# A change to a kernel

A Trainium2 kernel in raw Bass. Each change is traced through the code before it is run; then its result is given, and at the end why.

## The inputs

From the reference program:

~~~python
kernel_name = 'mk_audio_tower_d2_tok_audfeat1024_r4_10583d'
~~~

The reference program's inputs, by name, type and shape:

~~~text
x: float32 [64, 64, 256]
L0_tok_W1: float32 [1024, 256]
L0_tok_b1: float32 [256]
L0_tok_W2: float32 [256, 256]
L0_tok_b2: float32 [256]
L0_attn_w_q: float32 [256, 256]
L0_attn_w_k: float32 [256, 256]
L0_attn_w_v: float32 [256, 256]
L0_attn_w_o: float32 [256, 256]
L0_ffn_w_gate: float32 [256, 8]
L0_ffn_w_expert: float32 [256, 256]
L0_ffn_b_expert: float32 [256]
L1_attn_phazor_real: float32 [256]
L1_attn_phazor_imag: float32 [256]
L1_attn_phazor_init_real: float32 [256]
L1_attn_phazor_init_imag: float32 [256]
L1_attn_last_conv_real: float32 [256]
L1_attn_last_conv_imag: float32 [256]
L1_ffn_Wg: float32 [256, 8]
L1_ffn_W1: float32 [8, 256, 512]
L1_ffn_W2: float32 [8, 256, 512]
L1_ffn_W3: float32 [8, 512, 256]
~~~

## The kernel

This version passes the check below. Parts that the changes do not touch are left out, as marked.

~~~python
from contextlib import ExitStack
import concourse.bass as bass
from concourse import mybir
F32 = mybir.dt.float32
BF16 = mybir.dt.bfloat16
I32 = mybir.dt.int32
ALU = mybir.AluOpType
ACT = mybir.ActivationFunctionType
AX = mybir.AxisListType.X
def audio_tower_kernel(
    nc, x, W1, b1, W2, b2, w_q, w_k, w_v, w_o, w_gate, w_expert, b_expert,
    ph_re, ph_im, pi_re, pi_im, lc_re, lc_im, Wg, M1, M2, M3, out,
):
    P = 128
    B, V, T_IN = x.shape
    DM = W1.shape[1]
    CH = DM // P
    STRIDE = 8
    L = T_IN // STRIDE
    NTOK = B * L
    TILES = NTOK // P
    TS = 4
    STEPS = TILES // TS
    SB = B // STEPS
    SN = TS * P
    BT = P // L
# ... lines 27 to 30 left out
    E = w_gate.shape[1]
# ... lines 32 to 36 left out
    MAGIC = 12582912.0
# ... lines 38 to 47 left out
    HALVED = [FULL + n for n, kind in enumerate(ORDER) if kind == "T"]
# ... lines 49 to 54 left out
    assert L == 32 and BT == TS and HD == 16 and STEPS == 4 and SLOTS % 2 == 0 and FULL % 2 == 1
# ... lines 56 to 60 left out
    with ExitStack() as ctx:
        def sb(name, shape, dt=F32):
            return ctx.enter_context(nc.sbuf_tensor(name, shape, dt))
        def sem(name):
            return ctx.enter_context(nc.semaphore(name))
# ... lines 66 to 87 left out
        b1c = sb("b1c", [P, CH])
# ... lines 89 to 95 left out
        wm = sb("wm", [P, 4])
        wmi = sb("wmi", [P, 4])
        wsum = sb("wsum", [P, 4])
        H = sb("H", [P, TILES, DM])
# ... lines 100 to 111 left out
        KT = sb("KT", [P, TS, DBLK, 64])
# ... lines 113 to 119 left out
        VX_W = BT * TS * NH * VW
        W1s = part(M1s, VX_W, STRIDE * DM).rearrange("p (r d) -> p r d", r=STRIDE)
        h1T = part(M1s, VX_W + STRIDE * DM, CH * SN).rearrange("p (c n) -> p c n", c=CH)
        xin = part(M3s, 0, 2 * SB * T_IN).rearrange("p (u b t) -> p u b t", u=2, b=SB)
        xr = part(M2s, 0, 2 * STRIDE * SN).rearrange("p (u r b l) -> p u r b l", u=2, r=STRIDE, b=SB)
        xin_r = xin.rearrange("p u b (l r) -> p u r b l", r=STRIDE)
        RH = 3
        Vx = part(M1s, 0, BT * TS * NH * VW).rearrange("p (b t h n) -> p b t h n", b=BT, t=TS, h=NH)
        xT = part(x1, 0, CH * SN).rearrange("p (c n) -> p c n", c=CH)
        wraw = part(KT, 0, 4 * CH * DM).rearrange("p (w n) -> p w n", w=4)
# ... lines 130 to 133 left out
        biases = part(N3, 0, 2 * DM).rearrange("p (a d) -> p a d", a=2)
# ... lines 135 to 173 left out
        sv = sb("sv", [P, 20, CH])
        CT = sb("CT", [P, CH, L + 1])
        ST = sb("ST", [P, CH, L + 1])
        Wr = sb("Wr", [P, CH, L])
        Wi = sb("Wi", [P, CH, L])
        tmpT = sb("tmpT", [P, 4, CH, L])
# ... lines 180 to 200 left out
        bank = [psum[:, i, :] for i in range(8)]
        def banks(i):
            return psum[:, i:i + 2, :].rearrange("p a b -> p (a b)")
        d_w1, d_x0, d_x1, d_w2, d_b, d_att = (
            sem(n) for n in "d_w1 d_x0 d_x1 d_w2 d_b d_att".split())
        d_we, d_vec, d_moe, d_m3, d_vp = (
            sem(n) for n in "d_we d_vec d_moe d_m3 d_vp".split())
        d_xs = [sem(f"d_xs{i}") for i in range(STEPS)]
        d_copied, d_fetch0, d_fetch1, d_deliver, d_zero = (
            sem(n) for n in "d_copied d_fetch0 d_fetch1 d_deliver d_zero".split())
        d_acc = [sem(f"d_acc{i}") for i in range(STEPS)]
        v_gate_table, v_gate_slot, p_gate_table = (
            sem(n) for n in "v_gate_table v_gate_slot p_gate_table".split())
        g_const, g_pow, g_input_im, g_turned, v_state_re, v_state_im = (
            sem(n) for n in "g_const g_pow g_input_im g_turned v_state_re v_state_im".split())
        g_decay = sem("g_decay")
        v_tile, v_dst, v_ssm_added = (sem(n) for n in "v_tile v_dst v_ssm_added".split())
        v_chain, v_ask, v_batch_in, v_xq_rows, v_batch_att, v_oq_rows = (
            sem(n) for n in "v_chain v_ask v_batch_in v_xq_rows v_batch_att v_oq_rows".split())
        v_att_added, v_norm2, v_scales, v_qk, v_less_max, v_probsT = (
            sem(n) for n in "v_att_added v_norm2 v_scales v_qk v_less_max v_probsT".split())
        v_att_rows, v_abs_sum, v_ternary, v_ssm_out, v_mask = (
            sem(n) for n in "v_att_rows v_abs_sum v_ternary v_ssm_out v_mask".split())
        v_mask2, v_slot_expert, v_exp, v_gated, v_gate_in = (
            sem(n) for n in "v_mask2 v_slot_expert v_exp v_gated v_gate_in".split())
        v_logit_gap, v_norm3_in, v_norm4_in, v_columns_read, v_hot, v_row, v_src = (
            sem(n) for n in "v_logit_gap v_norm3_in v_norm4_in v_columns_read v_hot v_row v_src".split())
        v_kept, v_ffn_added, v_ranked, v_scan_in = (sem(n) for n in "v_kept v_ffn_added v_ranked v_scan_in".split())
        v_norm1_in, v_att_scale, a_norm1, a_att_quant, a_in_quant, a_norm2 = (
            sem(n) for n in "v_norm1_in v_att_scale a_norm1 a_att_quant a_in_quant a_norm2".split())
        p_abs_sum, p_ternaryT, p_layer1, p_layer2, p_batch_in, p_xqT = (
            sem(n) for n in "p_abs_sum p_ternaryT p_layer1 p_layer2 p_batch_in p_xqT".split())
        p_qkv, p_scores, p_values, p_batch_att, p_oqT, p_proj = (
            sem(n) for n in "p_qkv p_scores p_values p_batch_att p_oqT p_proj".split())
        p_norm2T, p_expert, p_places, p_places2, p_norm3T, p_ssm_rows = (
            sem(n) for n in "p_norm2T p_expert p_places p_places2 p_norm3T p_ssm_rows".split())
        p_norm4T, p_logits, p_slotT, p_up_h, p_up_g, p_actT = (
            sem(n) for n in "p_norm4T p_logits p_slotT p_up_h p_up_g p_actT".split())
        p_down, p_table = (
            sem(n) for n in "p_down p_table".split())
        a_norm3, a_norm4, a_ternaryT, a_pad, a_hidden, a_xqT = (
            sem(n) for n in "a_norm3 a_norm4 a_ternaryT a_pad a_hidden a_xqT".split())
        a_qkv, a_exp, a_oqT, a_norm2T, a_norm3T, a_norm4T = (
            sem(n) for n in "a_qkv a_exp a_oqT a_norm2T a_norm3T a_norm4T".split())
        a_pair_gate, a_gate, a_decay, a_slotT, a_silu, a_actT = (
# ... lines 246 to 253 stand in the diff
                eng.wait_ge(s, n)
        def done(slot, lag):
            return max(0, min(STEPS, slot - lag + 1))
        def together_of(i):
            return i - (D_LAG - B_LAG) + 1
        NORM2_ACT = 2
        def delivered(j):
            return 16 * (j + 1 + sum(h <= j for h in HALVED))
        def step_of(slot, lag):
            i = slot - lag
            return i if 0 <= i < STEPS else None
        LAGS = range(6)
        A_LAG, B_LAG, C_LAG, D_LAG, N_LAG, S_LAG = LAGS
        SLOTS_OF_STEPS = STEPS + C_LAG
        @block.sync
        def _(sp):
            w1_v = W1.rearrange("(v s r) d -> s v r d", s=2, r=STRIDE)
            xv = x.rearrange("b v t -> v b t")
            def load_x(i):
                s_x = (d_x0, d_x1)[i % 2]
# ... lines 274 to 282 stand in the diff
            sp.dma_start(W2s[:], W2.rearrange("(c p) d -> p c d", p=P)).then_inc(d_w2, 16)
            load_x(1)
            sp.dma_start(WE[:, :, 0:DM], w_expert.rearrange("(c p) d -> p c d", p=P)).then_inc(d_we, 16)
            sp.dma_start(WE[:, :, DM:], w_gate.rearrange("(c p) d -> p c d", p=P)).then_inc(d_we, 16)
            sp.dma_start(Wgs[:], Wg.rearrange("(c p) d -> p c d", p=P)).then_inc(d_we, 16)
            for i in range(2, STEPS):
                sp.wait_ge(a_plane, RH)
                wait(sp, a_sorted, i - 2)
                sp.wait_ge(v_plane, (STRIDE - RH) * (i - 1))
                load_x(i)
            sp.wait_ge(g_const, 20)
            sp.dma_start(acc[NTOK:NTOK + P, :], zeros).then_inc(d_zero, 16)
            for i in range(STEPS):
                sp.wait_ge(a_qkv, TS * (i + 1))
                if i > 0:
                    sp.wait_ge(p_values, BT * i)
                for b in range(BT):
                    for t in range(TS):
                        sp.dma_start(Vx[32 * t:32 * t + 32, b, t].rearrange("k h n -> k (h n)"),
                                     vtok[32 * b:32 * b + 32, t].rearrange("k h n -> k (h n)")).then_inc(d_vp, 16)
                if i == 1:
                    sp.wait_ge(a_sorted, STEPS - 1)
                    sp.wait_ge(v_plane, (STRIDE - RH) * STEPS)
                    sp.dma_start(M3s[:], M3.rearrange("e (c p) d -> p e c d", p=P)).then_inc(d_m3, 16)
                if i == 2:
                    sp.wait_ge(p_layer1, CH * STEPS)
                    sp.dma_start(M2s[:], M2.rearrange("e (c p) h -> p e c h", p=P)).then_inc(d_moe, 16)
            sp.wait_ge(p_values, BT * STEPS)
            sp.wait_ge(p_layer2, TS * STEPS)
            sp.dma_start(M1s[:], M1.rearrange("e (c p) h -> p e c h", p=P)).then_inc(d_moe, 16)
            for i in range(STEPS):
                sp.wait_ge(a_norm4, TS * (i + 1))
                sp.dma_start(xs_tiles[:, TS * i:TS * (i + 1), :], X4[i]).then_inc(d_xs[i], 16)
                sp.wait_ge(v_ssm_added, i + 1)
                sp.dma_start(acc_tiles[:, TS * i:TS * (i + 1), :], H[:, TS * i:TS * (i + 1), :]).then_inc(d_acc[i], 16)
            sp.wait_ge(d_deliver, delivered(MIXED - 1))
            sp.dma_start(out_rows.rearrange("(p r) d -> p (r d)", p=P),
                         acc[0:NTOK, :].rearrange("(p r) d -> p (r d)", p=P)).then_inc(d_copied, 16)
            sp.wait_ge(d_copied, 16)
            sp.wait_ge(d_deliver, delivered(SLOTS - 1))
        @block.gpsimd
        def _(pool):
# ... lines 325 to 327 left out
            for t, v in ((ident_b, 0.0), (ident, 0.0), (tri_b, 1.0), (batch_mean, 1.0 / L), (ones_e, 1.0),
# ... lines 329 to 340 left out
            bm = batch_mean[:].rearrange("p (a b) -> p a b", b=L)
            gp.affine_select(out=bm, in_=bm, compare_op=ALU.is_ge, fill=0.0, base=0,
                             pattern=[[-L, BT], [0, L]], channel_multiplier=1).then_inc(g_const, 1)
            pool.wait_ge(g_const, 17)
            gp.affine_select(out=bm, in_=bm, compare_op=ALU.is_ge, fill=0.0, base=L - 1,
                             pattern=[[L, BT], [0, L]], channel_multiplier=-1).then_inc(g_const, 1)
# ... lines 347 to 361 left out
            power(sv[:, 3, :], sv[:, 2, :])
            def cbl(u):
                return u.rearrange("p (c b l) -> p c b l", c=CH, l=L)
            def table(a):
                return a.rearrange("p c (a l) -> p c a l", a=1).to_broadcast([P, CH, SB, L])
# ... lines 367 to 370 left out
            def turn_re(i):
                uRs = uR[i % 2]
                pool.wait_ge(v_state_re, i + 1)
                gp.tensor_tensor(cbl(uRs), cbl(uRs), table(CT[:, :, 0:L]), ALU.mult).then_inc(g_turned, 1)
            def turn_im(i):
                pool.wait_ge(v_state_im, i + 1)
                gp.tensor_tensor(cbl(uI), cbl(uI), table(ST[:, :, 0:L]), ALU.mult).then_inc(g_turned, 1)
            for slot in range(SLOTS_OF_STEPS):
                iA, iB, iC, iD, iN, iS = (step_of(slot, lag) for lag in LAGS)
                if iA == 0:
                    pool.wait_ge(a_decay, 1)
                    gp.memset(RT, 0.0).then_inc(g_decay, 1)
                    pool.wait_ge(g_decay, 1)
                    rt = RT.rearrange("p (c b l) -> p c b l", c=CH, l=L)
                    for c in range(CH):
                        gp.tensor_scalar(rt[:, c, :, 1:L], rt[:, c, :, 1:L], sv[:, 4, c:c + 1], None, ALU.add
# ... lines 387 to 436 left out
            def deliver(j):
# ... lines 438 to 444 left out
                elif j < FULL:
                    to = acc[0:FIRST * P, :]
                elif j < MIXED:
# ... lines 448 to 472 left out
            for j in range(SLOTS):
                split = j - 1 in HALVED
                if split:
# ... lines 476 to 484 left out
                if j == 9:
                    rstd_norm4(3)
                if split:
                    deliver_high(j - 1)
                elif 0 < j <= MIXED:
                    deliver(j - 1)
                elif j > MIXED + 1:
                    deliver(j - 2)
            deliver(SLOTS - 2)
            deliver(SLOTS - 1)
        @block.scalar
# ... lines 496 to 524 stand in the diff
                    a.activation(Eb[:, b % 2], Eb[:, b % 2], ACT.Exp).then_inc(a_exp, 1)
            def gate_exp(i):
                act.wait_ge(v_gate_in, i + 1)
                a.activation(r0[:, 3], r0[:, 2], ACT.Exp).then_inc(a_gate, 1)
            def norm(S, i, rows, ready, signal):
                act.wait_ge(ready, i + 1)
                for t in range(TS):
                    a.activation(rows[:, t, :], H[:, TS * i + t, :], ACT.Identity, bias=S["am"][:, t:t + 1],
                                 scale=S["rstd"][:, t:t + 1]).then_inc(signal, 1)
            def att_columns(i):
                act.wait_ge(p_oqT, i + 1)
                wait(act, p_proj, TS * i)
                a.activation(oqT[:].rearrange("p c n -> p (c n)"), bank[3].bitcast(BF16), ACT.Copy).then_inc(a_oqT, 1)
            def att_quant(i):
                act.wait_ge(v_att_scale, i + 1)
                for t in range(TS):
                    r = a.activation(O[i % 2][:, t, :], O[i % 2][:, t, :], ACT.Copy, bias=MAGIC,
                                     scale=SD["s"][:, t:t + 1])
                r.then_inc(a_att_quant, 1)
            def norm2_rows(i):
                act.wait_ge(v_norm2, i + 1)
                for t in range(TS):
                    a.activation(O[i % 2][:, t, :], H[:, TS * i + t, :], ACT.Identity, bias=SD["am"][:, t:t + 1],
                                 scale=SD["rstd"][:, t:t + 1]).then_inc(a_norm2, 1)
            def norm2_columns(i):
                act.wait_ge(p_norm2T, i + 1)
                a.activation(xT.rearrange("p c n -> p (c n)"), banks(0), ACT.Copy).then_inc(a_norm2T, 1)
            def expert_rows(i, tiles=range(TS)):
                wait(act, v_ffn_added, i)
                for t in tiles:
                    act.wait_ge(p_expert, TS * i + t + 1)
                    a.activation(EO[:, t, :], bank[6 + t % 2][:, 0:DE], ACT.Copy).then_inc(a_expert, 1)
            def keys_masked(i):
                act.wait_ge(v_qk, i + 1)
                kT = ktok[:, 1, :].rearrange("p (t n k) -> p t n k", t=TS, n=DBLK)
                for h in range(2):
                    r = a.activation(KT[:, :, :, 32 * h:32 * (h + 1)], kT, ACT.Copy, scale=head_mask[:, h:h + 1])
                r.then_inc(a_k_masked, 1)
# ... lines 563 to 580 stand in the diff
                    gate_exp(iN)
                if together:
                    act.wait_ge(v_norm1_in, together_of(iB))
                    wait(act, p_expert, TS * done(slot - 1, D_LAG))
                    wait(act, v_xq_rows, iB)
                    for t in range(TS):
                        r = a.activation(x1[:, t, :], H[:, TS * iB + t, :], ACT.Identity, bias=nm1[:, t:t + 1],
                                         scale=SB1["rstd"][:, t:t + 1])
                    r.then_inc(a_norm1, 1)
                    att_quant(iD)
                elif iD is not None:
                    att_quant(iD)
                if iN is not None and (iN <= 1):
                    gate_exp(iN)
                if iC is not None and (together or iA is None):
                    exps(iC, range(0, 2))
                if together:
                    act.wait_ge(v_scales, iB + 1)
# ... lines 599 to 612 stand in the diff
                                     ).then_inc(a_ternaryT, 1)
                if iD is not None:
                    att_columns(iD)
                if iB is not None:
                    act.wait_ge(p_xqT, iB + 1)
                    wait(act, p_qkv, TS * iB)
                    a.activation(xqT[:].rearrange("p c n -> p (c n)"), bank[4].bitcast(BF16), ACT.Copy).then_inc(a_xqT, 1)
                if iA is not None and iA > 0:
                    hidden(1)
                if iC is not None and iN is None:
                    exps(iC, range(2, BT))
                if iA is not None and iC is not None:
                    embed(iA)
                if iB is not None:
# ... lines 627 to 631 left out
                    for t in range(TS):
                        act.wait_ge(p_qkv, TS * iB + t + 1)
                        qk = bank[(3, 5)[t % 2]]
                        a.activation(qtok[:, t, :], qk[:, 0:DM], ACT.Copy, scale=SB1["sw"][:, 0, t:t + 1])
                        a.activation(ktok[:, 0, DM * t:DM * (t + 1)], qk[:, DM:2 * DM], ACT.Copy,
                                     scale=SB1["sw"][:, 1, t:t + 1])
                        a.activation(vtok[:, t, :, 0:HD],
                                     bank[(2, 4)[t % 2]][:, 0:DM].rearrange("p (h d) -> p h d", d=HD),
                                     ACT.Copy, scale=SB1["sw"][:, 2, t:t + 1]).then_inc(a_qkv, 1)
                if iA is not None and iA > 0 and iC is None:
                    embed(iA)
                if iC is not None and iN is not None:
                    exps(iC, range(2, BT))
                if iN is not None:
# ... lines 646 to 650 left out
                    a.activation(xT3, banks(0), ACT.Copy).then_inc(a_norm3T, 1)
# ... lines 652 to 664 left out
            def norm4_columns(i):
                act.wait_ge(p_norm4T, i + 1)
                wait(act, p_logits, i)
                a.activation(x4T[i].rearrange("p c n -> p (c n)"), banks(0), ACT.Copy).then_inc(a_norm4T, 1)
            def table_rows(n):
                act.wait_ge(v_hot, n + 1)
                a.activation(tables[n][:, :, :, 1, :], in_slot[n], ACT.Copy, scale=row_p[:, 0:1]).then_inc(a_part, 1)
            def gap_exp(n, ts):
                act.wait_ge(v_logit_gap, n)
                a.activation(rs[:, 4, ts], rs[:, 3, ts], ACT.Exp).then_inc(a_pair_gate, 1)
# ... lines 675 to 692 left out
            a.activation(xT3, banks(4), ACT.Copy).then_inc(a_norm3T, 1)
# ... lines 694 to 698 left out
            def last_norm3_columns():
                act.wait_ge(p_norm3T, STEPS)
                act.wait_ge(v_columns_read, 1)
                for c in range(CH):
                    r = a.activation(xT3[:, SN * c:SN * (c + 1)], bank[(1, 7)[c]], ACT.Copy)
# ... lines 704 to 707 left out
            def late_norm4_columns(i):
                act.wait_ge(p_norm4T, i + 1)
                act.wait_ge(p_logits, i)
                for c in range(CH):
                    r = a.activation(x4T[i][:, c, :], bank[(1, 7)[c]], ACT.Copy)
                r.then_inc(a_norm4T, 1)
            def slot_rows(j, u):
                act.wait_ge(p_slotT, j + 1)
                a.activation(xrT[:, u].rearrange("p c n -> p (c n)"), bank[0][:, 0:DM], ACT.Copy).then_inc(a_slotT, 1)
# ... lines 717 to 719 left out
            def slot_act(j, u):
                act.wait_ge(p_actT, j + 1)
                a.activation(actT[:, u].rearrange("p c n -> p (c n)"), bank[4 + u], ACT.Copy).then_inc(a_actT, 1)
            def slot_out(j):
# ... lines 724 to 731 left out
                a.activation(yrow[:, j % 4, :], bank[6][:, 0:DM], ACT.Copy, scale=gate_slot[:, COLUMN[j]:COLUMN[j] + 1]
# ... lines 733 to 769 left out
        def _(dve):
            v = nc.vector
            chain = [0]
            def ln(ins):
                chain[0] += 1
                ins.then_inc(v_chain, 1)
                return chain[0]
            def own(n=None):
                dve.wait_ge(v_chain, chain[0] if n is None else n)
            asked = [0]
            def ask(ins):
                asked[0] += 1
# ... lines 782 to 800 stand in the diff
            ln(v.tensor_tensor(bias_rest, biases, hi, ALU.subtract))
            own()
            ln(v.tensor_copy(mid, bias_rest))
            ln(v.tensor_scalar(bias3[:], hi, ident[:, 0:1], None, ALU.mult))
            own()
            ln(v.tensor_tensor(bias_rest, bias_rest, mid, ALU.subtract))
# ... lines 807 to 812 stand in the diff
            ln(v.tensor_tensor(t[5], pr, pr, ALU.mult))
            ln(v.tensor_tensor(t[6], pim, pim, ALU.mult))
            ln(v.tensor_scalar(t[7], pr, -1.0, None, ALU.mult))
            ln(v.tensor_scalar(t[8], pim, -1.0, None, ALU.mult))
            own()
# ... lines 818 to 824 stand in the diff
            own()
            ln(v.tensor_tensor(t[9], t[9], t[10], ALU.add))
            own()
            ln(v.reciprocal(t[11], t[9]))
            own()
            ln(v.tensor_tensor(t[12], pr, t[11], ALU.mult))
            ln(v.tensor_tensor(t[13], pim, t[11], ALU.mult))
            own()
            ln(v.tensor_tensor(t[12], t[12], t[10], ALU.add))
            own()
            ln(v.tensor_tensor(t[14], t[12], t[12], ALU.mult))
# ... lines 836 to 853 stand in the diff
                ln(v.memset(CT[:, :, 0:1], 1.0))
                ln(v.memset(ST[:, :, 0:1], 0.0))
                ln(v.tensor_tensor(CT[:, :, 1:2], one(t[12]), one(t[3]), ALU.mult))
                ln(v.tensor_tensor(ST[:, :, 1:2], one(t[13]), one(t[3]), ALU.mult))
                own()
                n = 1
                while n < L:
                    cn = CT[:, :, n:n + 1].to_broadcast([P, CH, n])
                    sn = ST[:, :, n:n + 1].to_broadcast([P, CH, n])
                    q = [tmpT[:, k, :, 0:n] for k in range(4)]
                    ln(v.tensor_tensor(q[0], CT[:, :, 1:n + 1], cn, ALU.mult))
# ... lines 865 to 873 left out
                bc = lambda k: one(vec[:, k, :]).to_broadcast([P, CH, L])
                ln(v.tensor_tensor(q[0], CT[:, :, 0:L], bc(2), ALU.mult))
                ln(v.tensor_tensor(q[1], ST[:, :, 0:L], bc(3), ALU.mult))
                ln(v.tensor_tensor(q[2], CT[:, :, 0:L], bc(3), ALU.mult))
                ln(v.tensor_tensor(q[3], ST[:, :, 0:L], bc(2), ALU.mult))
# ... lines 879 to 891 left out
                dve.wait_ge(a_decay, 1)
                ln(v.tensor_tensor(t[18], t[14], t[4], ALU.mult))
                ln(v.scalar_tensor_tensor(t[19], t[16], -1.0, t[4], ALU.mult, ALU.mult))
            def norm_stats(S, rows, written=None):
                read = []
                for t_ in range(TS):
                    if written is not None and t_ < TS - 1:
                        own(written[t_])
                    elif written is not None:
# ... lines 901 to 911 left out
            def scales(S, rows, weights, signal, later=0):
                ln(v.tensor_reduce(S["am"][:], rows, AX, ALU.max, apply_absolute_value=True))
# ... lines 914 to 919 left out
                inverse = ln(v.reciprocal(S["s"][:], S["sa"][:]))
                for n_, (w_, extra) in enumerate(weights):
                    ln(v.tensor_scalar(S["sw"][:, n_, :], S["sa"][:], wm[:, w_:w_ + 1], extra, ALU.mult, ALU.mult))
# ... lines 923 to 926 left out
            def row_max(i, b):
                dve.wait_ge(p_scores, BT * i + b + 1)
                return ln(v.tensor_reduce(mx[:, b % 2, :], score_rows(b), AX, ALU.max))
            def less_max(i, b, found):
                own(found)
                wait(dve, v_probsT, BT * i + b - 1)
                m = mx[:, b % 2, :].rearrange("p (h a) -> p h a", a=1).to_broadcast([P, NH, 32])
# ... lines 934 to 945 left out
            te = lambda a_: a_.rearrange("p (t a) -> p t a", a=1).to_broadcast([P, a_.shape[-1], E])
            rw = lambda n_: rank_w[:].rearrange("p (a e) -> p a e", a=1).to_broadcast([P, n_, E])
            def best(logits, m, tie, oh, s1_, s2_):
                ln(v.tensor_reduce(m, logits, AX, ALU.max))
                own()
                chosen(logits, m, tie, oh, s1_, s2_)
            def chosen(logits, m, tie, oh, s1_, s2_):
# ... lines 953 to 957 left out
                ln(v.tensor_reduce(tie, s2_, AX, ALU.max))
# ... lines 959 to 961 left out
            cbl = lambda a_: a_.rearrange("p (c b l) -> p c b l", c=CH, l=L)
            tab = lambda a_: a_.rearrange("p c (a l) -> p c a l", a=1).to_broadcast([P, CH, SB, L])
            def top_expert(i):
# ... lines 965 to 967 left out
                own(ln(v.tensor_reduce(m, lg0, AX, ALU.max)))
# ... lines 969 to 972 left out
                own(ln(v.tensor_reduce(tie, r0[:, 1], AX, ALU.max)))
                v.tensor_tensor(mask_b[:, TS * i:TS * (i + 1), :], r0[:, 1], te(tie), ALU.is_equal).then_inc(v_mask, 1)
            def expert_gate(i, z):
# ... lines 976 to 980 left out
                ln(v.tensor_reduce(rg[:, 3, :], r0[:, 3], AX, ALU.add))
                dve.wait_ge(v_kept, i + 1)
                ln(v.tensor_reduce(rg[:, 2, :], r0[:, 4], AX, ALU.add))
                own()
                ln(v.reciprocal(rg[:, 4, :], rg[:, 3, :]))
# ... lines 986 to 988 left out
            def expert_part(i, tiles):
                return [ln(v.scalar_tensor_tensor(H[:, TS * i + t_, :], EO[:, t_, 0:DM], rg[:, 5, t_:t_ + 1],
                                                  H[:, TS * i + t_, :], ALU.mult, ALU.add)) for t_ in tiles]
            def expert_sum(i, added=()):
                added = list(added) + expert_part(i, range(len(added), TS - 1))
                t_ = TS - 1
                v.scalar_tensor_tensor(H[:, TS * i + t_, :], EO[:, t_, 0:DM], rg[:, 5, t_:t_ + 1], H[:, TS * i + t_, :],
                                       ALU.mult, ALU.add).then_inc(v_ffn_added, 1)
                norm_stats(SE, lambda t_: H[:, TS * i + t_, :], added + [(v_ffn_added, i + 1)])
# ... lines 998 to 1034 left out
            def state_angle(i):
                uRs = uR[i % 2]
                dve.wait_ge(v_state_re, i + 1)
                ln(v.tensor_tensor(cbl(uRs), cbl(uRs), tab(CT[:, :, 0:L]), ALU.mult))
                dve.wait_ge(v_state_im, i + 1)
                ln(v.tensor_tensor(cbl(uI), cbl(uI), tab(ST[:, :, 0:L]), ALU.mult))
# ... lines 1041 to 1044 left out
            def ssm_added(i, S, rows):
                dve.wait_ge(p_ssm_rows, i + 1)
                hh = H[:, TS * i:TS * (i + 1), :].rearrange("p t d -> p (t d)")
# ... lines 1048 to 1053 left out
                norm_stats(S, lambda t_: H[:, TS * i + t_, :])
# ... lines 1055 to 1084 left out
            def att_quant(i):
                dve.wait_ge(a_att_quant, i + 1)
                wait(dve, p_oqT, i)
                v.tensor_scalar(oq[:], O[i % 2][:], MAGIC, 127.0, ALU.subtract, ALU.min).then_inc(v_oq_rows, 1)
            def att_added(i):
                added = []
                for t_ in range(TS):
                    dve.wait_ge(p_proj, TS * i + 2 * (t_ // 2) + 2)
                    hrow = H[:, TS * i + t_, :]
# ... lines 1094 to 1098 left out
                norm_stats(SD, lambda t_: H[:, TS * i + t_, :], added + [(v_att_added, i + 1)])
                ask_rstd(SD)
            def att_norm2(i):
# ... lines 1102 to 1105 left out
                for t_ in range(TS):
                    r = v.tensor_scalar(O[i % 2][:, t_, :], H[:, TS * i + t_, :], SD["mv"][:, t_, 0:1],
                                        SD["rstd"][:, t_:t_ + 1], ALU.subtract, ALU.mult)
                r.then_inc(v_norm2, 1)
            def in_stats(i):
                dve.wait_ge(a_embed, i + 1)
                norm_stats(SB1, lambda t_: H[:, TS * i + t_, :])
# ... lines 1113 to 1121 left out
            def att_rows(i):
# ... lines 1123 to 1128 left out
                sums = [ln(v.reciprocal(recs[k], rows[k][:, :, :, HD:VW])) for k in range(4)]
                for k in range(4):
                    own(sums[k])
                    r = v.tensor_tensor(O[i % 2][:, :, HB * HD * k:HB * HD * (k + 1)].rearrange("p t (h d) -> p h t d", d=HD),
                                        rows[k][:, :, :, 0:HD], recs[k].to_broadcast([P, HB, TS, HD]), ALU.mult)
                r.then_inc(v_att_rows, 1)
                dve.wait_ge(v_att_rows, i + 1)
            for slot in range(SLOTS_OF_STEPS):
                iA, iB, iC, iD, iN, iS = (step_of(slot, lag) for lag in LAGS)
# ... lines 1138 to 1155 left out
                elif iB is not None:
# ... lines 1157 to 1164 left out
                if iB is not None:
                    if not together:
                        mean, r_ = SB1["mv"][:, :, 0], SB1["rstd"]
                        for t_ in range(TS):
                            ln(v.tensor_scalar(x1[:, t_, :], H[:, TS * iB + t_, :], mean[:, t_:t_ + 1],
# ... lines 1170 to 1177 left out
                    if not together:
                        dve.wait_ge(v_scales, iB + 1)
                        for t_ in range(TS):
                            ln(v.tensor_scalar(x1[:, t_, :], x1[:, t_, :], SB1["s"][:, t_:t_ + 1], MAGIC,
# ... lines 1182 to 1185 left out
                    dve.wait_ge(a_in_quant, together_of(iB))
                if iB is not None:
                    wait(dve, p_xqT, iB)
                    v.tensor_scalar(xq[:], x1[:], MAGIC, 127.0, ALU.subtract, ALU.min).then_inc(v_xq_rows, 1)
                if iN is not None:
                    expert_added(iN, bank[6])
                if iS is not None:
                    if iS == 0:
                        dve.wait_ge(a_k_masked, STEPS)
                        dve.wait_ge(g_decay, 1 + CH)
                    state_re(iS)
                if iC is not None:
# ... lines 1198 to 1204 stand in the diff
                if iN is not None:
                    answered()
                    minus_mean(SE, v_norm3_in)
                if iD is not None:
                    att_added(iD)
                if iS is not None:
                    state_im(iS)
                if iC is not None:
                    turn(iC, 2)
                    turn(iC, 3)
                if iD is not None:
                    att_norm2(iD)
                values_first = iA is not None and iC is not None
# ... lines 1218 to 1229 left out
            eb = lambda a_, n_: a_.rearrange("p (a e) -> p a e", a=1).to_broadcast([P, n_, E])
            kt = lambda a_, n_: a_.rearrange("p k (t a) -> p k t a", a=1).to_broadcast([P, 2, a_.shape[2], n_])
# ... lines 1232 to 1239 left out
            def top_one(lo, n, z):
# ... lines 1241 to 1244 left out
                ln(v.tensor_reduce(rs[:, 0, ts], fresh, AX, ALU.max))
# ... lines 1246 to 1257 left out
            def whole(out, counts, half, rows=P):
                own(ln(v.tensor_scalar(out, counts, half, rows * MAGIC, ALU.add, ALU.add)))
                own(ln(v.tensor_scalar(out, out, rows * MAGIC, 1.0 / rows, ALU.subtract, ALU.mult)))
            def first_slots(counts, n, ts):
# ... lines 1262 to 1278 left out
                pairs = ln(v.tensor_tensor(ra[:, 5:7, 0:n], ra[:, 0:2, 0:n], ra[:, 4:5, 0:n].to_broadcast([P, 2, n, E]),
# ... lines 1280 to 1282 left out
                own(pairs)
                where = ln(v.tensor_reduce(rs[:, 5:7, 0:n], ra[:, 5:7, 0:n], AX, ALU.add))
# ... lines 1285 to 1287 left out
                near = ln(v.tensor_scalar(slot_in[:, :, 0:n], rs[:, 5:7, 0:n], -(P - 1) / 2, P * MAGIC, ALU.add, ALU.add))
# ... lines 1289 to 1291 left out
                slots = ln(v.tensor_scalar(slot_in[:, :, 0:n], slot_in[:, :, 0:n], P * MAGIC, 1.0 / P,
# ... lines 1293 to 1384 left out
            def pair_slots(n, halves=False):
                ln(v.tensor_tensor(ra[:, 5:7, 0:n], ra[:, 0:2, 0:n], ra[:, 4:5, 0:n].to_broadcast([P, 2, n, E]), ALU.mult))
                own()
                ln(v.tensor_reduce(rs[:, 5:7, 0:n], ra[:, 5:7, 0:n], AX, ALU.add))
# ... lines 1389 to 1392 left out
            def spread_halves(n):
# ... lines 1394 to 1397 left out
                own(ln(v.tensor_scalar(half, low, HP * MAGIC, None, ALU.add)))
                own(ln(v.scalar_tensor_tensor(half, half, -HP * MAGIC, first, ALU.add, ALU.add)))
                own(ln(v.tensor_tensor(at, at, half, ALU.add)))
            def slots_hot(which, tiles, n, s):
                v.tensor_tensor(in_slot[which], kt(s[:, :, 0:tiles], n),
                                slot_no[:, 0:n].rearrange("p (k t s) -> p k t s", k=1, t=1).to_broadcast([P, 2, tiles, n]),
# ... lines 1404 to 1413 left out
            def rows_hot(i):
                v.tensor_tensor(in_row[i], kt(row_of[:, :, TS * i:TS * (i + 1)], P),
                                row_no[:].rearrange("p (k t s) -> p k t s", k=1, t=1).to_broadcast([P, 2, TS, P]),
                                ALU.is_equal).then_inc(v_row, 1)
            def experts_of(which, lo, n, ends):
                ln(v.tensor_tensor(cmp[which][:, 0:n], eb(ends, n),
                                   slot_no[:, 0:n].rearrange("p (s a) -> p s a", a=1).to_broadcast([P, n, E]), ALU.is_le))
                own()
                ln(v.tensor_reduce(exf[:, lo:lo + n], cmp[which][:, 0:n], AX, ALU.add))
# ... lines 1423 to 1432 left out
            def token_of(z, lo, n):
                f = [src_f[:, k, lo:lo + n] for k in range(3)]
                ln(v.tensor_reduce(f[1], z[:, 0:2 * n].rearrange("p (w s) -> p s w", w=2), AX, ALU.add))
# ... lines 1436 to 1447 left out
            def pair_first(ts):
                return ln(v.reciprocal(gates[:, 0, ts], rs[:, 7, ts]))
# ... lines 1450 to 1475 left out
            def slot_gates(which, lo, n, z):
                dve.wait_ge(p_gate_table, which + 1)
                v.tensor_reduce(gate_slot[:, lo:lo + n], z[:, 0:3 * n].rearrange("p (m s) -> p s m", m=3), AX, ALU.add
# ... lines 1479 to 1592 left out
            slot_gates(2, FULL, REST, bank[7])
            with dve.Fori(0, REST // 2) as t_:
                slot_gate(2 * t_ + FULL + 1, 0)
                slot_gate(2 * t_ + FULL + 2, 1)
        @block.tensor
        def _(pe):
            mm = nc.tensor.matmul
            tr = nc.tensor.transpose
            def keep_busy(n, z):
                for _ in range(n):
                    mm(z, ident_b[:], bias3[:].rearrange("p a d -> p (a d)"), start=True, stop=True)
            def layer1(i, c, lo=0, hi=STRIDE):
# ... lines 1605 to 1613 stand in the diff
                        pe.wait_ge(a_plane, r + 1)
                    elif c == 0 and r == 0:
                        pe.wait_ge(a_sorted, i)
                    last = mm(bank[6 + c], W1s[:, r, P * c:P * (c + 1)],
                              xr[:, i % 2, r].rearrange("p b l -> p (b l)"),
                              start=(n == 0), stop=(n == STRIDE - 1))
                if hi == STRIDE:
                    last.then_inc(p_layer1, 1)
            def layer2(i):
                pe.wait_ge(a_hidden, CH * (i + 1))
                if i == 0:
                    pe.wait_ge(d_w2, 16)
                    pe.wait_ge(v_biases, 1)
                for t in range(TS):
# ... lines 1628 to 1630 left out
                    mm(z, ones_b[:], bias3[:, 0, :], start=False, stop=True).then_inc(p_layer2, 1)
# ... lines 1632 to 1684 left out
            def places0(i, to):
# ... lines 1686 to 1690 left out
                for n in range(here):
                    mm(z, ones_b[:], mk[:, n:n + 1, :].to_broadcast([P, TS, E]), start=False, stop=False)
                for t in range(TS - 1):
                    last = mm(z[:, t + 1:TS, :], ones_b[:], mk[:, here + t:here + t + 1, :].to_broadcast([P, TS - 1 - t, E]),
# ... lines 1695 to 1745 left out
            def qkv(i, slot):
                pe.wait_ge(a_xqT, i + 1)
                if slot < STEPS:
                    wait(pe, v_att_rows, done(slot, C_LAG))
                else:
                    wait(pe, a_oqT, done(slot, D_LAG))
                pe.wait_ge(v_xq_rows, i + 1)
                for t in range(TS):
                    wait(pe, a_qkv, TS * i + t - 1)
                    for c in range(CH):
                        mm(bank[(3, 5)[t % 2]], xqT[:, c, P * t:P * (t + 1)],
                           WT[:, c, 0:2, :].rearrange("p w d -> p (w d)"), start=(c == 0), stop=(c == CH - 1))
                    for c in range(CH):
                        last = mm(bank[(2, 4)[t % 2]][:, 0:DM], xqT[:, c, P * t:P * (t + 1)],
# ... lines 1760 to 1766 stand in the diff
            pe.wait_ge(g_const, 19)
            pe.wait_ge(v_abs_sum, 1)
            mm(bank[2][:, 0:4], ones[:], wsum[:], start=True, stop=True).then_inc(p_abs_sum, 1)
            layer1(0, 1)
            layer2(0)
            pe.wait_ge(v_ternary, 1)
            for c in range(CH):
                for w in range(4):
                    for o in range(CH):
                        last = tr(bank[4 + c].bitcast(BF16)[:, DM * w + P * o:DM * w + P * (o + 1)],
                                  wter[:, w, o, P * c:P * (c + 1)], ident_b[:])
# ... lines 1778 to 1826 left out
            pe.wait_ge(a_embed, STEPS)
            expert_rows(0)
            for slot in range(STEPS, SLOTS_OF_STEPS):
                iA, iB, iC, iD, iN, iS = (step_of(slot, lag) for lag in LAGS)
# ... lines 1831 to 1870 left out
            def places2(n, lo, hi, counted, z):
                pe.wait_ge(v_mask2, n + 1)
                w = hi - lo + counted
                zt = z[:, 0:w * E].rearrange("p (t e) -> p t e", e=E)
                mm(zt, tri_b[:], mask2[:, lo:lo + w, :], start=True, stop=False)
                for t in range(lo + w - 1):
                    here = max(t + 1, lo)
                    last = mm(zt[:, here - lo:w, :], ones_b[:], mask2[:, t:t + 1, :].to_broadcast([P, lo + w - here, E]),
# ... lines 1879 to 2070 left out
~~~

## The check

Each version is built for the chip and then run in the instruction-level simulator with its race detector on. The run must end, and the outputs must be finite and agree with the reference within bounds. A version can fail by a data race, a semaphore race, a deadlock, NaN or inf, wrong values, a read of memory that it has not written, or a refusal by the build. The simulator fills memory that was never written with NaN and refuses most reads of bytes that still belong to an earlier tile.

## Change 1, to the kernel above

~~~diff
--- before.py
+++ after.py
@@ -246,8 +246,8 @@
             sem(n) for n in "a_pair_gate a_gate a_decay a_slotT a_silu a_actT".split())
         a_slot_out, a_embed, a_expert, a_k_masked, a_part = (
             sem(n) for n in "a_slot_out a_embed a_expert a_k_masked a_part".split())
-        a_sorted, v_biases, a_plane, v_plane = (
-            sem(n) for n in "a_sorted v_biases a_plane v_plane".split())
+        a_sorted, v_biases, a_plane, v_plane, v_weight_scale, a_weights, d_b1, d_w1_rest = (
+            sem(n) for n in "a_sorted v_biases a_plane v_plane v_weight_scale a_weights d_b1 d_w1_rest".split())
         block = ctx.enter_context(nc.Block())
         def wait(eng, s, n):
             if n > 0:
@@ -274,9 +274,10 @@
                 sp.dma_start(xin[0:64, i % 2], xv[:, SB * i:SB * (i + 1), :]).then_inc(s_x, 16)
                 sp.dma_start(xin[64:128, i % 2, :, 0:T_IN - STRIDE],
                              xv[:, SB * i:SB * (i + 1), STRIDE:T_IN]).then_inc(s_x, 16)
-            load_x(0)
-            for s in range(2):
-                sp.dma_start(W1s[64 * s:64 * s + 64], w1_v[s]).then_inc(d_w1, 16)
+            sp.dma_start(xin[0:64, 0], xv[:, 0:SB, :]).then_inc(d_x0, 16)
+            for lo, hi, s_w in ((RH, STRIDE, d_w1), (0, RH, d_w1_rest)):
+                for s in range(2):
+                    sp.dma_start(W1s[64 * s:64 * s + 64, lo:hi], w1_v[s][:, lo:hi, :]).then_inc(s_w, 16)
             for n, w in enumerate((w_q, w_k, w_v, w_o)):
                 sp.dma_start(wraw[:, n, :].rearrange("p (c i) -> p c i", c=CH),
                              w.rearrange("(c p) i -> p c i", p=P)).then_inc(d_att, 16)
@@ -496,29 +497,31 @@
         def _(act):
             a = nc.scalar
             def pad(i):
-                act.wait_ge((d_x0, d_x1)[i % 2], 32 * (i // 2 + 1))
+                act.wait_ge((d_x0, d_x1)[i % 2], 32 * ((i + 1) // 2) + (16 if i % 2 == 0 else 0))
                 a.activation(xin[64:128, i % 2, :, T_IN - STRIDE:T_IN],
                              xin[64:128, i % 2, :, T_IN - STRIDE - 1:T_IN - STRIDE].to_broadcast([64, SB, STRIDE]),
                              ACT.Copy).then_inc(a_pad, 1)
+            def sort_first():
+                act.wait_ge(d_x0, 16)
+                a.activation(xr[64:128, 0, :, :, L - 1],
+                             xin[0:64, 0, :, T_IN - 1:T_IN].rearrange("p b (r t) -> p r b t", r=1)
+                             .to_broadcast([64, STRIDE, SB, 1]).rearrange("p r b t -> p r (b t)"),
+                             ACT.Copy).then_inc(a_pad, 1)
+                for r in range(RH):
+                    a.activation(xr[0:64, 0, r], xin_r[0:64, 0, r], ACT.Copy)
+                    a.activation(xr[64:128, 0, r, :, 0:L - 1], xin_r[0:64, 0, r, :, 1:L], ACT.Copy).then_inc(a_plane, 1)
             def sort_x(i):
                 act.wait_ge(a_pad, i + 1)
-                if i == 0:
-                    for r in range(RH):
-                        a.activation(xr[:, 0, r], xin_r[:, 0, r], ACT.Copy).then_inc(a_plane, 1)
-                    return
                 wait(act, p_layer1, CH * (i - 1))
                 a.activation(xr[:, i % 2, 0:RH], xin_r[:, i % 2, 0:RH], ACT.Copy).then_inc(a_sorted, 1)
+            act.dma_start(biases[:, 0, :], b2.partition_broadcast(P)).then_inc(d_b, 16)
+            act.dma_start(biases[:, 1, :], b_expert.partition_broadcast(P)).then_inc(d_b, 16)
             for n, v in enumerate((ph_re, ph_im, pi_re, pi_im, lc_re, lc_im)):
                 act.dma_start(vec[:, n, :], v.rearrange("(c p) -> p c", p=P),
                               allow_slow_non_contiguous=True).then_inc(d_vec, 16)
-            act.dma_start(b1c[:], b1.rearrange("(c p) -> p c", p=P), allow_slow_non_contiguous=True).then_inc(d_b, 16)
-            act.dma_start(biases[:, 0, :], b2.partition_broadcast(P)).then_inc(d_b, 16)
-            act.dma_start(biases[:, 1, :], b_expert.partition_broadcast(P)).then_inc(d_b, 16)
-            pad(0)
-            sort_x(0)
-            act.wait_ge(v_exp, 1)
-            a.activation(sv[:, 4, :], sv[:, 5, :], ACT.Exp, scale=-1.0).then_inc(a_decay, 1)
-            act.wait_ge(d_b, 48)
+            act.dma_start(b1c[:], b1.rearrange("(c p) -> p c", p=P), allow_slow_non_contiguous=True).then_inc(d_b1, 16)
+            sort_first()
+            act.wait_ge(d_b1, 16)
             def exps(i, batches):
                 for b in batches:
                     act.wait_ge(v_less_max, BT * i + b + 1)
@@ -563,18 +566,36 @@
             for slot in range(SLOTS_OF_STEPS):
                 iA, iB, iC, iD, iN, iS = (step_of(slot, lag) for lag in LAGS)
                 together = iB is not None and iD is not None
+                def embed(i, pairs=range(2)):
+                    for k in pairs:
+                        act.wait_ge(p_layer2, TS * i + 2 * (k + 1))
+                        r = a.activation(H[:, TS * i + 2 * k:TS * i + 2 * k + 2, :].rearrange("p t d -> p (t d)"),
+                                         bank[6 + k], ACT.Copy)
+                    if pairs[-1] == 1:
+                        r.then_inc(a_embed, 1)
                 def hidden(c):
                     act.wait_ge(p_layer1, CH * iA + c + 1)
                     wait(act, p_layer2, TS * iA)
                     a.activation(h1T[:, c, :], bank[6 + c], ACT.Relu, bias=b1c[:, c:c + 1]).then_inc(a_hidden, 1)
-                if iA is not None:
+                if iA == 0:
+                    hidden(0)
+                    act.wait_ge(v_weight_scale, 1)
+                    for w in range(4):
+                        r = a.activation(wraw[:, w, :], wraw[:, w, :], ACT.Copy, bias=MAGIC, scale=wmi[:, w:w + 1])
+                    r.then_inc(a_weights, 1)
+                    hidden(1)
+                    act.wait_ge(v_exp, 1)
+                    a.activation(sv[:, 4, :], sv[:, 5, :], ACT.Exp, scale=-1.0).then_inc(a_decay, 1)
+                    embed(0, range(0, 1))
+                    pad(1)
+                    embed(0, range(1, 2))
+                    sort_x(1)
+                elif iA is not None:
                     if iA + 1 < STEPS:
                         pad(iA + 1)
                     if iC is not None and not together:
                         exps(iC, range(0, 2))
                     hidden(0)
-                    if iA == 0:
-                        hidden(1)
                     if iA + 1 < STEPS:
                         sort_x(iA + 1)
                 if iN is not None and not (iN <= 1):
@@ -599,14 +620,7 @@
                     for t in range(TS):
                         r = a.activation(x1[:, t, :], x1[:, t, :], ACT.Copy, bias=MAGIC, scale=SB1["s"][:, t:t + 1])
                     r.then_inc(a_in_quant, 1)
-                def embed(i):
-                    for k in range(2):
-                        act.wait_ge(p_layer2, TS * i + 2 * (k + 1))
-                        r = a.activation(H[:, TS * i + 2 * k:TS * i + 2 * k + 2, :].rearrange("p t d -> p (t d)"),
-                                         bank[6 + k], ACT.Copy)
-                    r.then_inc(a_embed, 1)
                 if iA == 0:
-                    embed(0)
                     for c in range(CH):
                         act.wait_ge(p_ternaryT, c + 1)
                         a.activation(WT[:, c].rearrange("p w d -> p (w d)"), bank[4 + c].bitcast(BF16), ACT.Copy
@@ -782,19 +796,22 @@
                 ins.then_inc(v_ask, 1)
             def answered(later=0):
                 dve.wait_ge(g_pow, asked[0] - later)
+            def sort_first():
+                dve.wait_ge(d_x0, 16)
+                for r in range(RH, STRIDE):
+                    v.tensor_copy(xr[0:64, 0, r], xin_r[0:64, 0, r])
+                    v.tensor_copy(xr[64:128, 0, r, :, 0:L - 1], xin_r[0:64, 0, r, :, 1:L]).then_inc(v_plane, 1)
             def sort_x(i):
                 dve.wait_ge(a_pad, i + 1)
                 wait(dve, p_layer1, CH * (i - 1))
                 for r in range(RH, STRIDE):
                     v.tensor_copy(xr[:, i % 2, r], xin_r[:, i % 2, r]).then_inc(v_plane, 1)
-            sort_x(0)
+            sort_first()
             dve.wait_ge(g_const, 17)
             ln(v.tensor_reduce(head_sum[:], ident[:].rearrange("p (b d) -> p b d", d=HD), AX, ALU.add))
             own()
             ln(v.tensor_reduce(head_mask[:], head_sum[:].rearrange("p (n h) -> p h n", h=2), AX, ALU.add))
-            dve.wait_ge(d_att, 64)
-            v.tensor_reduce(wsum[:], wraw, AX, ALU.add, apply_absolute_value=True).then_inc(v_abs_sum, 1)
-            dve.wait_ge(d_b, 48)
+            dve.wait_ge(d_b, 32)
             hi, mid = bias_part[:, 0], bias_part[:, 1]
             ln(v.tensor_copy(hi, biases))
             own()
@@ -807,6 +824,8 @@
             ln(v.scalar_tensor_tensor(bias3[:], mid, ident[:, 1:2], bias3[:], ALU.mult, ALU.add))
             own()
             v.scalar_tensor_tensor(bias3[:], bias_rest, ident[:, 2:3], bias3[:], ALU.mult, ALU.add).then_inc(v_biases, 1)
+            dve.wait_ge(d_att, 64)
+            v.tensor_reduce(wsum[:], wraw, AX, ALU.add, apply_absolute_value=True).then_inc(v_abs_sum, 1)
             dve.wait_ge(d_vec, 96)
             pr, pim = vec[:, 0, :], vec[:, 1, :]
             t = [sv[:, k, :] for k in range(20)]
@@ -818,7 +837,9 @@
             v.tensor_tensor(t[5], t[5], t[6], ALU.add).then_inc(v_exp, 1)
             ln(v.tensor_tensor(t[7], t[7], pr, ALU.max))
             ln(v.tensor_tensor(t[8], t[8], pim, ALU.max))
-            own()
+            dve.wait_ge(p_abs_sum, 1)
+            own(ln(v.tensor_scalar(wm[:], bank[2][:, 0:4], 1.0 / (DM * DM), 1e-5, ALU.mult, ALU.max)))
+            v.reciprocal(wmi[:], wm[:]).then_inc(v_weight_scale, 1)
             ln(v.tensor_tensor(t[9], t[7], t[8], ALU.max))
             own()
             ln(v.tensor_scalar(t[10], t[9], 0.0, None, ALU.is_equal))
@@ -836,18 +857,12 @@
             ln(v.tensor_tensor(t[15], t[13], t[13], ALU.mult))
             own()
             ask(v.tensor_tensor(t[2], t[14], t[15], ALU.add))
-            dve.wait_ge(p_abs_sum, 1)
-            ln(v.tensor_scalar(wm[:], bank[2][:, 0:4], 1.0 / (DM * DM), 1e-5, ALU.mult, ALU.max))
-            own()
-            ln(v.reciprocal(wmi[:], wm[:]))
-            own()
-            for w in range(4):
-                ln(v.tensor_scalar(wraw[:, w, :], wraw[:, w, :], wmi[:, w:w + 1], MAGIC, ALU.mult, ALU.add))
-            own()
+            dve.wait_ge(a_weights, 1)
             allw = wraw.rearrange("p w n -> p (w n)")
             ln(v.tensor_scalar(allw, allw, MAGIC, 1.0, ALU.subtract, ALU.min))
             own()
             v.tensor_scalar(wter.rearrange("p w c n -> p (w c n)"), allw, -1.0, None, ALU.max).then_inc(v_ternary, 1)
+            sort_x(1)
             one = lambda a_: a_.rearrange("p (c a) -> p c a", a=1)
             def ssm_tables():
                 answered()
@@ -1198,7 +1213,7 @@
                     turn(iC, 0)
                     turn(iC, 1)
                     minus_max_pair(iC, 2)
-                if iA is not None and iA + 1 < STEPS:
+                if iA is not None and 0 < iA < STEPS - 1:
                     sort_x(iA + 1)
                 if iB == 0:
                     ssm_tables()
@@ -1605,9 +1620,12 @@
                 if c == 0 and lo == 0:
                     if i == 0:
                         pe.wait_ge(d_w1, 32)
+                        pe.wait_ge(a_pad, 1)
                     wait(pe, a_embed, i)
                 order = list(range(RH, STRIDE)) + list(range(RH))
                 for n, r in list(enumerate(order))[lo:hi]:
+                    if c == 0 and i == 0 and r == 0:
+                        pe.wait_ge(d_w1_rest, 32)
                     if c == 0 and r >= RH:
                         pe.wait_ge(v_plane, (STRIDE - RH) * i + r - RH + 1)
                     elif c == 0 and i == 0:
@@ -1760,7 +1778,7 @@
                                   WT[:, c, 2, :], start=(c == 0), stop=(c == CH - 1))
                     last.then_inc(p_qkv, 1)
             pe.wait_ge(g_const, 8)
-            pe.wait_ge(d_x0, 32)
+            pe.wait_ge(d_x0, 16)
             for _ in range(52):
                 mm(bank[2][:, 0:P], ones_b[:], ones_b[:], start=True, stop=True)
             layer1(0, 0)
~~~

### Trace

1. The diff, hunk by hunk.
 - Semaphores: adds `v_weight_scale, a_weights, d_b1, d_w1_rest`.
 - SP: the step-0 load becomes one DMA into `xin[0:64, 0]`. W1 is split into planes 3..7 (`d_w1`) and 0..2 (`d_w1_rest`).
 - ACT head: `pad` has a new count; `sort_first` writes `xr[:, 0]` from `xin[0:64, 0]`; the `b1c` load moves to `d_b1`; Exp into `sv[:, 4]` moves away.
 - ACT slot 0: `embed` is defined earlier and split; ACT rounds `wraw`; `pad(1)` and `sort_x(1)` come later. The old `embed(0)` call and definition go.
 - DVE head: `sort_first`, `d_b` count 32, `v_abs_sum` after `v_biases`, `wm`/`wmi` earlier, the `wraw` multiply replaced by a wait, `sort_x(1)` hoisted; the slot condition becomes `0 < iA < STEPS - 1`.
 - PE: `d_x0` 16, a new `a_pad` wait, a new `d_w1_rest` wait.

2. Are there enough semaphores? The printed declarations, four `d_xs` and four `d_acc` included, come to roughly 130, and four are added. The Trainium skill's overview gives 256 on the core, of which some are reserved, so there is likely room.

3. `d_x0`/`d_x1` counts. Step 0 now gives 16 and steps 1, 2, 3 give 32 each. `pad(1)` waits 32*1+0=32 on `d_x1`. `pad(2)` waits 32*(3//2)+16=48 on `d_x0`, which is 16+32. `pad(3)` waits 32*2=64 on `d_x1`. Each wait is the full total of every DMA issued so far on that semaphore, so no partial completion of two DMAs meets it. For the waits of 16, could `load_x(2)` fill the count? It is issued after `a_plane` 3 and `v_plane` 5, both of which follow the first DMA's full 16. Not possible.

4. Does `xr[:, 0]` hold the same values? With SN=512, L=32 and SB=16, the old upper half held x shifted by 8, that is x[8(l+1)+r], with its last eight times filled from x[T_IN-1]. The new copies put `xin_r[0:64, 0, r, :, 1:L]` into columns 0..30, which is x[8(l+1)+r], and column 31 receives `xin[0:64, 0, :, T_IN - 1:T_IN]` for all eight r. Same values. Shapes agree: [64,16,31] with [64,16,31], and [64,8,16] for the edge.

5. Who covers each byte of `xr[:, 0]` before PE reads it? Planes 3..7 come from DVE, with `v_plane` 1..5 on the second copy of each pair; planes 0..2 come from ACT with `a_plane` 1..3; column 31 of the upper half for all planes comes from ACT's first activation with `a_pad` 1. PE adds `pe.wait_ge(a_pad, 1)` before any plane. The lower-half copy has no increment, but it precedes the signalled one on the same engine, whose queue is strict FIFO. DVE columns 0..30 and ACT column 31 are disjoint bytes. Covered.

6. Is the edge operand legal? It is a [64, 8 with step 0, 16 with step T_IN] source at partition 0, and a destination at partition 64 with element step L. Both take partitions from dim 0 and have few free dims. The view ends in `rearrange("p r b t -> p r (b t)")` with t of size 1; mathematically this is one step of T_IN. Whether the builder merges a unit dim of different stride is not printed; a small refusal risk remains. In the partition-shifted copies each engine has one tensor input, so the Vector quadrant hang rule (two SBUF inputs) does not apply.

7. Refill of `xin` slot 0 and later slots. `load_x(2)` waits `a_plane` 3 and `v_plane` 5. ACT's edge read is ahead of `a_plane` in the FIFO. `load_x(3)` waits `a_sorted` 1 and `v_plane` 10: DVE's hoisted `sort_x(1)` brings 5 more, so 10. `0 < iA < 3` then gives `sort_x(2)` and `sort_x(3)`: 20 in total, the number SP awaits for M3. `a_sorted` comes from `sort_x(1..3)`, 3 in total, as `STEPS - 1` requires. `a_pad` is 1 from `sort_first`, then 2, 3, 4, so `a_pad >= i + 1` still holds its meaning.

8. W1 planes. `order` is 3,4,5,6,7,0,1,2. Both DMAs of planes 3..7 give `d_w1` 32, awaited first. At r == 0, ahead of r=1 and r=2, `pe.wait_ge(d_w1_rest, 32)` covers the rest. `layer1(0, 1)` follows on the same queue. Covered.

9. Biases. `d_b` now has only the two `biases` DMAs, 32, and DVE waits 32. `b1c` has `d_b1` 16, which ACT awaits before `hidden`. No printed line waits on 48 any longer.

10. Weight scale. DVE's abs-sum reads `wraw` after `d_att` 64 and signals `v_abs_sum`; PE's matmul of `wsum` into bank 2 signals `p_abs_sum`; DVE then reads bank 2, `own(ln(...))` orders `wm` before the reciprocal, and `v_weight_scale` releases ACT. So ACT's in-place write of `wraw` follows the abs-sum read, and DVE's `allw` read follows `a_weights`, raised by the last of four FIFO activations. Does PE write bank 2 during DVE's read? After `p_abs_sum` PE runs `layer1(0, 1)` in bank 7, `layer2(0)`, then stops on `v_ternary`, which DVE signals after the read. `embed` reads layer 2 from banks 6 and 7; layer 2's output line is left out. No conflict shows.

11. The removed `own()` after t[7], t[8]. `own` with no argument, or with the returned count, waits for the whole chain up to that count. The new `own(ln(wm))` has a count above t[7] and t[8], so t[9]'s reads are ordered. The `own()` removed after `ask` guarded `wmi` and `wraw`, now carried by the two new semaphores.

12. Rounding. ACT computes `scale * in + bias` as one fused step with one rounding, where DVE used multiply then add. MAGIC is 1.5*2^23, so both give round-to-integer and differ only when the product rounds onto a half. That is rare, and the Copy needs an immediate bias with a per-partition scale, both allowed by the ScalarE page.

13. Deadlock by hand. ACT: `sort_first`, `hidden(0)` (PE `layer1(0, 0)`, fed by the DVE and ACT sorts). Next `v_weight_scale`, which needs DVE past `v_biases`, `v_abs_sum`, `d_vec`, `v_exp` and PE's `p_abs_sum`; PE reaches that after `layer1(0, 0)` with no need of `hidden(1)`. Then `a_weights`, `hidden(1)` from `layer1(0, 1)`, `a_decay` (DVE's `v_exp` is already issued), `embed` first pair after `p_layer2` 2, `pad(1)`, second pair after 4, `sort_x(1)`. PE's `layer2(0)` needs `a_hidden` 2, `d_w2`, `v_biases`: available. DVE waits `a_weights`, signals `v_ternary`, then waits `a_pad` 2, which ACT gives without `p_ternaryT`. `d_x1`'s load is not gated. Pool's `a_decay` wait follows `power` on an `ask` that DVE issues before `a_weights`. No cycle.

14. `embed` split. `range(0, 1)[-1]` is 0, so no increment; `range(1, 2)[-1]` is 1, so `a_embed` rises once. Later calls use `range(2)` and rise once. `a_embed` totals 4. In the later slots `hidden(1)` is still called by `iA > 0`, and slot 0 calls it once itself.

15. Weighing. No missing count, cycle or unordered access appears. The riskiest new access is PE's read of column 31 in the upper half of `xr[:, 0]`, written by a separate activation; `pe.wait_ge(a_pad, 1)` closes it. What remains is the unit-dim merge of the edge view at build time and the rare rounding tie. The forecast is a pass.

Verdict before the run: it passes the check (chance of passing: 86 in 100).

### Result

The version passed the check.

## Why change 1 passed

A near version failed with a semaphore race:

~~~text
SemaphoreRace: PE (I-3038) waits for semaphore $100 d_w1 >= 32, which can be met by SP (I-53) (incremented it to 16), SP (I-54) (incremented it to 32) and also by SP (I-55) (incremented it to 48), SP (I-56) (incremented it to 64): on hardware the wait may pass after either.
~~~

From that version to this one:

~~~diff
--- before.py
+++ after.py
@@ -247,6 +247,6 @@
         a_slot_out, a_embed, a_expert, a_k_masked, a_part = (
             sem(n) for n in "a_slot_out a_embed a_expert a_k_masked a_part".split())
-        a_sorted, v_biases, a_plane, v_plane, v_weight_scale, a_weights, d_b1 = (
-            sem(n) for n in "a_sorted v_biases a_plane v_plane v_weight_scale a_weights d_b1".split())
+        a_sorted, v_biases, a_plane, v_plane, v_weight_scale, a_weights, d_b1, d_w1_rest = (
+            sem(n) for n in "a_sorted v_biases a_plane v_plane v_weight_scale a_weights d_b1 d_w1_rest".split())
         block = ctx.enter_context(nc.Block())
         def wait(eng, s, n):
@@ -276,7 +276,7 @@
                              xv[:, SB * i:SB * (i + 1), STRIDE:T_IN]).then_inc(s_x, 16)
             sp.dma_start(xin[0:64, 0], xv[:, 0:SB, :]).then_inc(d_x0, 16)
-            for lo, hi in ((RH, STRIDE), (0, RH)):
+            for lo, hi, s_w in ((RH, STRIDE, d_w1), (0, RH, d_w1_rest)):
                 for s in range(2):
-                    sp.dma_start(W1s[64 * s:64 * s + 64, lo:hi], w1_v[s][:, lo:hi, :]).then_inc(d_w1, 16)
+                    sp.dma_start(W1s[64 * s:64 * s + 64, lo:hi], w1_v[s][:, lo:hi, :]).then_inc(s_w, 16)
             for n, w in enumerate((w_q, w_k, w_v, w_o)):
                 sp.dma_start(wraw[:, n, :].rearrange("p (c i) -> p c i", c=CH),
@@ -1626,5 +1626,5 @@
                 for n, r in list(enumerate(order))[lo:hi]:
                     if c == 0 and i == 0 and r == 0:
-                        pe.wait_ge(d_w1, 64)
+                        pe.wait_ge(d_w1_rest, 32)
                     if c == 0 and r >= RH:
                         pe.wait_ge(v_plane, (STRIDE - RH) * i + r - RH + 1)
~~~

The place most easily broken is the split W1 load. Planes `RH..STRIDE` are wanted first and planes `0..RH` later, and PE waits twice, at two different points. In this version the loop carries `s_w`: two DMAs raise `d_w1` to 32 and two others raise `d_w1_rest` to 32. So `pe.wait_ge(d_w1, 32)` can be met only by the two DMAs it means, and `pe.wait_ge(d_w1_rest, 32)`, placed at `r == 0` after planes 3 to 7 in `order`, by the other two.

The near version put all four DMAs on `d_w1` and waited for 32 and then 64. The message names the result: PE I-3038 waits for `d_w1 >= 32`, meant for SP I-53 and I-54, while I-55 and I-56 also increment it and nothing holds them back.

The deciding rule is in the message and in the Trainium skill's DMA page: each DMA's 16 is made of separate engine increments, completion is not FIFO per issuing engine, and two DMAs in flight on one semaphore can fill each other's count. A partial sum of 32 could then stand while planes 3 to 7 are not all landed. A wait for the full total, such as 32 on `d_w1_rest`, has no such alternative.

On a chip. No chip run of this version is shown, and a pass in the simulator leaves that open.

The trace in hindsight. The forecast was right. Step 8 decided it in outcome, with "Both DMAs of planes 3..7 give `d_w1` 32, awaited first", but it did not say why the two halves need separate semaphores; step 3 applied that rule only to `d_x0` and `d_x1`. The run settles step 6's doubt about the unit-dim view at build and shows step 12's rounding stays within the check's bounds. Step 10 rested partly on a left-out line: the layer 2 output.

To carry over. When one DMA load is split so that a consumer can start on the first part, give each part its own semaphore unless the wait is for the full total or the other parts' increments are ordered after the wait or after the increments it counts, since otherwise a partial count does not tell which DMA landed.
